# A change to a kernel

A Trainium2 kernel in raw Bass. Each change is traced through the code before it is run; then its result is given, and at the end why.

## The inputs

The reference program's inputs, by name, type and shape:

~~~text
L0_attn_x: float32 [2, 1024, 128]
L0_attn_Wq: float32 [128, 128]
L0_attn_bq: float32 [128]
L0_attn_Wk: float32 [128, 128]
L0_attn_bk: float32 [128]
L0_attn_Wv: float32 [128, 128]
L0_attn_bv: float32 [128]
L0_attn_Wo: float32 [128, 128]
L0_attn_bo: float32 [128]
L0_ffn_w_gate: float32 [352, 128]
L0_ffn_w_up: float32 [352, 128]
L0_ffn_w_down: float32 [128, 352]
~~~

## The kernel

This version passes the check below.

~~~python
from contextlib import ExitStack
import concourse.bass as bass
from concourse import mybir
ALU = mybir.AluOpType
ACT = mybir.ActivationFunctionType
AX = mybir.AxisListType
F32 = mybir.dt.float32
F32R = mybir.dt.float32r
BF16 = mybir.dt.bfloat16
I32 = mybir.dt.int32
P = 128
BLOCK = 16
PER_CHUNK = 4
CHUNK = PER_CHUNK * P
LN_EPS = 1e-5
SCALE_FLOOR = 1e-12
TIE = 1.0 + 2.0 ** -21
SHIFT = 2.0 ** 22
LEAST = 1.5 * 2.0 ** 22
NEG_HIGH, NEG_LOW = -9984.0, -16.0
RSQRT_MAGIC = 1597463007.0
def layer_kernel(nc, x, wq, bq, wk, bk, wv, bv, wo, bo, w_gate, w_up, w_down, out):
    batches, seq, d = x.shape
    inner = w_gate.shape[0]
    tiles = batches * seq // P
    per_batch = seq // P
    chunks = tiles // PER_CHUNK
    k_parts = -(-inner // P)
    padded = k_parts * P
    last_part = inner - (k_parts - 1) * P
    blocks_h = inner // BLOCK
    blocks_x = CHUNK // BLOCK
    e_scale = float(d) ** -0.5
    assert d == P and seq % CHUNK == 0
    x_rows = x.rearrange("b s d -> (b s) d").rearrange("(t p) d -> p t d", p=P)
    out_rows = out.rearrange("b s d -> (b s) d").rearrange("(t p) d -> p t d", p=P)
    order = [0, 1, 2, 3, 4, 7, 6, 8, 5, 9, 15, 10, 14, 11, 13, 12]
    steps = tiles + 3
    qkv_of_step = {0: [("xnT", 1), ("qT", 1)], 1: [("kT", 1), ("vT", 1)], 2: [("v", 1)],
                   3: [("xnT", 2), ("qT", 2)], 4: [("kT", 2), ("vT", 2)], 5: [("v", 2), ("xnT", 3)],
                   6: [("qT", 3), ("kT", 3)], 7: [("vT", 3)], 8: [("v", 3)]}
    low_of_step = {1: ("q", 1), 2: ("k", 1), 4: ("q", 2), 5: ("k", 2), 7: ("q", 3), 8: ("k", 3)}
    layer_norm_of_step = {1: 2, 4: 3}
    quantised_from_step = {1: 0, 2: 3, 3: 7}
    assert tiles == 16 and per_batch == 8 and sorted(order) == list(range(tiles))
    def keys_of(p):
        return order[p] % per_batch + 1
    def halves(p):
        return -(-keys_of(p) // 4)
    def quantised_chunk(i, part):
        return next((c for c, first in quantised_from_step.items() if first + part == i), None)
    fills = [(k, 0) for k in ("xnT", "qT", "kT", "vT", "v", "wgT", "wuT", "xqT")]
    for i in range(steps):
        if 1 <= i <= tiles:
            fills += [(f"pT{h}", i - 1) for h in range(halves(i - 1))]
        if 3 <= i <= tiles + 2:
            fills.append(("down", i - 3))
        if 2 <= i <= tiles + 1:
            fills.append(("hT", i - 2))
        if 1 <= i <= tiles:
            fills.append(("yT", i - 1))
        if i == 1:
            fills.append(("wdT", 0))
        fills += qkv_of_step.get(i, [])
        if quantised_chunk(i, 3) is not None:
            fills.append(("xqT", quantised_chunk(i, 3)))
    place = {key: n for n, key in enumerate(fills)}
    outs_of_step = [[t for t in range(tiles) if min(max(order.index(t) + 2, t + 4), steps - 1) == i] for i in range(steps)]
    out_order = [t for ts in outs_of_step for t in ts]
    with ExitStack() as ctx:
        def sb(name, shape, dt=F32):
            return ctx.enter_context(nc.sbuf_tensor(name, shape, dt))
        def sem(name):
            return ctx.enter_context(nc.semaphore(name))
        x_sb = sb("x_sb", [P, tiles, d])
        wq_sb, wk_sb, wv_sb, wo_sb = (sb(n, [P, d]) for n in ("wq_sb", "wk_sb", "wv_sb", "wo_sb"))
        bq_col, bk_col, bv_col, bq_scaled = (sb(n, [P, 1]) for n in ("bq_col", "bk_col", "bv_col", "bq_scaled"))
        bo_all = sb("bo_all", [P, d])
        w_raw = sb("w_raw", [P, 3, padded])
        w_norm = sb("w_norm", [P, 3, padded])
        w_magic = sb("w_magic", [P, 3, padded], BF16)
        w_q = sb("w_q", [P, 3, padded])
        w_T = sb("w_T", [P, 3, padded])
        w_high, w_low = sb("w_high", [P, 2, padded], F32R), sb("w_low", [P, 2, padded], F32R)
        xq_high, xq_low = sb("xq_high", [P, tiles * P], F32R), sb("xq_low", [P, tiles * P], F32R)
        q_high, q_low = sb("q_high", [P, tiles * P], F32R), sb("q_low", [P, tiles * P], F32R)
        k_high, k_low = sb("k_high", [P, tiles * P], F32R), sb("k_low", [P, tiles * P], F32R)
        w_stat = sb("w_stat", [P, 3, 4, padded // BLOCK])
        ident = sb("ident", [P, P])
        ident_bf = sb("ident_bf", [P, P], BF16)
        mask = sb("mask", [P, 2, P], BF16)
        stats = sb("stats", [P, tiles, 6])
        mean_var = sb("mean_var", [P, tiles, 2])
        neg_mean = sb("neg_mean", [P, tiles])
        var_eps = sb("var_eps", [P, tiles])
        rstd = sb("rstd", [P, 2, tiles])
        newton = sb("newton", [P, 2, tiles])
        xn = sb("xn", [P, tiles * d])
        xn_T = sb("xn_T", [P, 2, CHUNK])
        x_norm = sb("x_norm", [P, tiles * d])
        x_magic = sb("x_magic", [P, tiles * d], BF16)
        xq_T = sb("xq_T", [P, 2, CHUNK])
        x_stat = sb("x_stat", [P, chunks, 4, blocks_x])
        q_T = sb("q_T", [P, tiles * P])
        k_T = sb("k_T", [P, tiles * P])
        v_T = sb("v_T", [P, CHUNK])
        v_sb = sb("v_sb", [P, tiles * d])
        neg_max = sb("neg_max", [P, tiles])
        row_sum = sb("row_sum", [P, tiles])
        row_inv = sb("row_inv", [P, tiles])
        p_sb = sb("p_sb", [P, 2, seq])
        p_T = sb("p_T", [P, 2, seq])
        y_T = sb("y_T", [P, 2, P])
        z_sb = sb("z_sb", [P, tiles, d])
        ffn_sb = sb("ffn_sb", [P, 2, d])
        x_ffn = sb("x_ffn", [P, tiles, d])
        tanh_g = sb("tanh_g", [P, 2, inner])
        gated = sb("gated", [P, 2, inner])
        h_sb = sb("h_sb", [P, 2, inner])
        h_norm = sb("h_norm", [P, 2, inner])
        h_magic = sb("h_magic", [P, 2, inner], BF16)
        h_round = sb("h_round", [P, 2, inner])
        h_q = sb("h_q", [P, 2, padded])
        h_T = sb("h_T", [P, 2, padded])
        h_stat = sb("h_stat", [P, 2, 4, blocks_h])
        scores = ctx.enter_context(nc.psum_tensor("scores", [P, seq], F32))
        gate = ctx.enter_context(nc.psum_tensor("gate", [P, 512], F32))
        up = ctx.enter_context(nc.psum_tensor("up", [P, 512], F32))
        z_ps = ctx.enter_context(nc.psum_tensor("z_ps", [P, 512], F32))
        shared = [ctx.enter_context(nc.psum_tensor(f"shared{n}", [P, 512], F32)) for n in range(3)]
        w_low_done = sem("w_low_done")
        xq_low_done = sem("xq_low_done")
        qk_low_done = sem("qk_low_done")
        x_loaded = [sem(f"x_loaded{c}") for c in range(chunks)]
        ffn_weights_loaded = [sem(f"ffn_weights_loaded{n}") for n in range(3)]
        attn_weights_loaded = sem("attn_weights_loaded")
        bo_loaded = sem("bo_loaded")
        wo_loaded = sem("wo_loaded")
        cleared = sem("cleared")
        rows_cleared = sem("rows_cleared")
        constants_ready = sem("constants_ready")
        bank_filled = sem("bank_filled")
        bank_copied = sem("bank_copied")
        bias_scaled = sem("bias_scaled")
        stats_done = sem("stats_done")
        rstd_steps = sem("rstd_steps")
        xn_done = sem("xn_done")
        rstd_done = sem("rstd_done")
        scores_done = sem("scores_done")
        max_done = sem("max_done")
        exp_done = sem("exp_done")
        sum_inverted = sem("sum_inverted")
        z_done = sem("z_done")
        z_scaled = sem("z_scaled")
        gate_up_done = sem("gate_up_done")
        tanh_done = sem("tanh_done")
        gated_done = sem("gated_done")
        h_done = sem("h_done")
        xffn_done = sem("xffn_done")
        out_done = sem("out_done")
        stored = sem("stored")
        class Quant:
            def __init__(self, kind, src, norm, magic, rounded, q, stat, factor):
                self.src, self.norm, self.magic, self.rounded, self.q, self.stat = src, norm, magic, rounded, q, stat
                self.factor = factor
                self.amax_done = sem(f"{kind}_amax_done")
                self.scales_done = sem(f"{kind}_scales_done")
                self.inverse_done = sem(f"{kind}_inverse_done")
                self.normed_done = sem(f"{kind}_normed_done")
                self.magic_done = sem(f"{kind}_magic_done")
                self.sum_done = sem(f"{kind}_sum_done")
                self.rounded_done = sem(f"{kind}_rounded_done")
                self.quantised_done = sem(f"{kind}_quantised_done")
        def by_block(ap):
            return ap.rearrange("p (b j) -> p b j", j=BLOCK)
        def spread(ap, n):
            return ap.rearrange("p (b o) -> p b o", o=1).to_broadcast([P, n, BLOCK])
        wide = [padded, padded, inner]
        w_quant = Quant("w", [w_raw[:, n, :wide[n]] for n in range(3)], [w_norm[:, n, :wide[n]] for n in range(3)],
                        [w_magic[:, n, :wide[n]] for n in range(3)], [w_norm[:, n, :wide[n]] for n in range(3)],
                        [w_q[:, n, :wide[n]] for n in range(3)],
                        [[w_stat[:, n, k, :wide[n] // BLOCK] for k in range(4)] for n in range(3)], 1.0)
        def of_chunk(t):
            return [t[:, c * CHUNK:(c + 1) * CHUNK] for c in range(chunks)]
        x_quant = Quant("x", of_chunk(xn), of_chunk(x_norm), of_chunk(x_magic), of_chunk(x_norm), of_chunk(x_norm),
                        [[x_stat[:, c, k, :] for k in range(4)] for c in range(chunks)], 1.0)
        h_quant = Quant("h", [h_sb[:, i % 2, :] for i in range(tiles)], [h_norm[:, i % 2, :] for i in range(tiles)],
                        [h_magic[:, i % 2, :] for i in range(tiles)], [h_round[:, i % 2, :] for i in range(tiles)],
                        [h_q[:, i % 2, :inner] for i in range(tiles)],
                        [[h_stat[:, i % 2, k, :] for k in range(4)] for i in range(tiles)], 2.0)
        def tile_cols(t, i):
            return t[:, i * P:(i + 1) * P]
        block = ctx.enter_context(nc.Block())
        @block.sync
        def _(sp):
            for c in range(chunks):
                sp.dma_start(x_sb[:, c * PER_CHUNK:(c + 1) * PER_CHUNK, :],
                             x_rows[:, c * PER_CHUNK:(c + 1) * PER_CHUNK, :]).then_inc(x_loaded[c], 16)
                if c == 0:
                    for t, w in ((wq_sb, wq), (wk_sb, wk), (wv_sb, wv)):
                        sp.dma_start(t[:, :], w).then_inc(attn_weights_loaded, 16)
                    for t, b in ((bq_col, bq), (bk_col, bk), (bv_col, bv)):
                        sp.dma_start(t[:, :], b.rearrange("(p o) -> p o", o=1)).then_inc(attn_weights_loaded, 16)
                    sp.dma_start(wo_sb[:, :], wo).then_inc(wo_loaded, 16)
            sp.dma_start(bo_all[:, :], bo.rearrange("(o n) -> o n", o=1).to_broadcast([P, d])).then_inc(bo_loaded, 16)
            for n, t in enumerate(out_order):
                sp.wait_ge(out_done, n + 1)
                sp.dma_start(out_rows[:, t, :], x_ffn[:, t, :]).then_inc(stored, 16)
            sp.wait_ge(stored, 16 * tiles)
        @block.gpsimd
        def _(pool):
            pool.memset(w_q[:, 2, inner:padded], 0.0).then_inc(cleared, 1)
            pool.memset(h_q[:, :, inner:padded], 0.0).then_inc(cleared, 1)
            pool.memset(ident[:, :], 0.0).then_inc(cleared, 1)
            pool.memset(ident_bf[:, :], 0.0).then_inc(cleared, 1)
            pool.memset(mask[:, :, :], 0.0).then_inc(cleared, 1)
            pool.wait_ge(cleared, 5)
            for t in (ident, ident_bf):
                pool.affine_select(out=t[:, :], in_=t[:, :], compare_op=ALU.not_equal, fill=1.0, base=0,
                                   pattern=[[-1, P]], channel_multiplier=1).then_inc(constants_ready, 1)
            for n, value in enumerate((NEG_HIGH, NEG_LOW)):
                pool.affine_select(out=mask[:, n, :], in_=mask[:, n, :], compare_op=ALU.is_ge, fill=value, base=0,
                                   pattern=[[-1, P]], channel_multiplier=1).then_inc(constants_ready, 1)
            def normalise(q, j):
                pool.wait_ge(q.inverse_done, j + 1)
                if q is h_quant and j >= 2:
                    pool.wait_ge(q.rounded_done, j - 1)
                n = q.stat[j][2].shape[1]
                pool.tensor_tensor(by_block(q.norm[j]), by_block(q.src[j]), spread(q.stat[j][2], n),
                                   ALU.mult).then_inc(q.normed_done, 1)
            def dequantise(q, j):
                pool.wait_ge(q.rounded_done, j + 1)
                if q is h_quant and j >= 2:
                    pool.wait_ge(bank_filled, place[("hT", j - 2)] + 1)
                n = q.stat[j][3].shape[1]
                pool.tensor_tensor(by_block(q.q[j]), by_block(q.rounded[j]), spread(q.stat[j][3], n),
                                   ALU.mult).then_inc(q.quantised_done, 1)
            def add_ffn(i):
                pool.wait_ge(bank_copied, place[("down", i)] + 1)
                pool.tensor_tensor(x_ffn[:, i, :], ffn_sb[:, i % 2, :], x_sb[:, i, :],
                                   ALU.add).then_inc(xffn_done, 1)
            def layer_norm(c):
                pool.wait_ge(rstd_done, 1)
                for t in range(c * PER_CHUNK, (c + 1) * PER_CHUNK):
                    pool.tensor_scalar(tile_cols(xn, t), x_sb[:, t, :], neg_mean[:, t:t + 1], rstd[:, 1, t:t + 1],
                                       ALU.add, ALU.mult).then_inc(xn_done, 1)
            def low_part(low, full, high, key, done):
                pool.wait_ge(bank_copied, place[key] + 1)
                pool.tensor_tensor(low, full, high.bitcast(F32), ALU.subtract).then_inc(done, 1)
            def low_weights(n, key):
                low_part(w_low[:, n, :], w_T[:, n, :], w_high[:, n, :], (key, 0), w_low_done)
            def low_xq(c):
                cols = slice(c * CHUNK, (c + 1) * CHUNK)
                low_part(xq_low[:, cols], xq_T[:, c % 2, :], xq_high[:, cols], ("xqT", c), xq_low_done)
            def low_qk(which, c):
                cols = slice(c * CHUNK, (c + 1) * CHUNK)
                if which == "q":
                    low_part(q_low[:, cols], q_T[:, cols], q_high[:, cols], ("qT", c), qk_low_done)
                else:
                    low_part(k_low[:, cols], k_T[:, cols], k_high[:, cols], ("kT", c), qk_low_done)
            normalise(w_quant, 0)
            normalise(w_quant, 1)
            normalise(x_quant, 0)
            dequantise(w_quant, 0)
            dequantise(w_quant, 1)
            dequantise(x_quant, 0)
            low_qk("q", 0)
            low_qk("k", 0)
            low_weights(0, "wgT")
            low_weights(1, "wuT")
            layer_norm(1)
            low_xq(0)
            normalise(w_quant, 2)
            for i in range(steps):
                if 1 <= i <= tiles:
                    dequantise(h_quant, i - 1)
                if i >= 3:
                    add_ffn(i - 3)
                if i < tiles:
                    normalise(h_quant, i)
                if quantised_chunk(i, 0) is not None:
                    normalise(x_quant, quantised_chunk(i, 0))
                if quantised_chunk(i, 2) is not None:
                    dequantise(x_quant, quantised_chunk(i, 2))
                if i == 0:
                    dequantise(w_quant, 2)
                if quantised_chunk(i, 3) is not None:
                    low_xq(quantised_chunk(i, 3))
                if i in layer_norm_of_step:
                    layer_norm(layer_norm_of_step[i])
                if i in low_of_step:
                    low_qk(*low_of_step[i])
        @block.scalar
        def _(act):
            for n, w in enumerate((w_gate, w_up)):
                whole = (k_parts - 1) * P
                act.dma_start(w_raw[:, n, 0:whole].rearrange("p (t k) -> p t k", k=d),
                              w[0:whole, :].rearrange("(t p) k -> p t k", p=P)).then_inc(ffn_weights_loaded[n], 16)
                act.dma_start(w_raw[0:last_part, n, whole:padded], w[whole:inner, :]).then_inc(ffn_weights_loaded[n], 16)
            act.dma_start(w_raw[:, 2, 0:inner], w_down).then_inc(ffn_weights_loaded[2], 16)
            def empty(key, dst, src=slice(0, CHUNK), func=ACT.Copy, high=None, **kw):
                n = place[key]
                act.wait_ge(bank_filled, n + 1)
                if high is not None:
                    act.activation(high, shared[n % 3][:, src], func, **kw)
                act.activation(dst, shared[n % 3][:, src], func, **kw).then_inc(bank_copied, 1)
            def magic(q, j):
                act.wait_ge(q.normed_done, j + 1)
                if q is h_quant and j >= 2:
                    act.wait_ge(q.rounded_done, j - 1)
                act.activation(q.magic[j], q.norm[j], ACT.Abs, scale=SHIFT).then_inc(q.magic_done, 1)
            def empty_qkv(kind, c):
                cols = slice(c * CHUNK, (c + 1) * CHUNK)
                if kind == "xnT":
                    empty(("xnT", c), xn_T[:, c % 2, :])
                if kind == "qT":
                    empty(("qT", c), q_T[:, cols], func=ACT.Relu, high=q_high[:, cols], bias=bq_scaled[:, :],
                          scale=e_scale)
                if kind == "kT":
                    empty(("kT", c), k_T[:, cols], func=ACT.Relu, high=k_high[:, cols], bias=bk_col[:, :])
                if kind == "vT":
                    empty(("vT", c), v_T[:, :], func=ACT.Relu, bias=bv_col[:, :])
                if kind == "v":
                    empty(("v", c), v_sb[:, cols])
            act.wait_ge(attn_weights_loaded, 16 * 6)
            act.activation(bq_scaled[:, :], bq_col[:, :], ACT.Copy, scale=e_scale).then_inc(bias_scaled, 1)
            act.wait_ge(bias_scaled, 1)
            empty_qkv("xnT", 0)
            magic(w_quant, 0)
            magic(w_quant, 1)
            empty_qkv("qT", 0)
            magic(x_quant, 0)
            empty_qkv("kT", 0)
            empty_qkv("vT", 0)
            empty_qkv("v", 0)
            empty(("wgT", 0), w_T[:, 0, :], slice(0, padded), high=w_high[:, 0, :])
            empty(("wuT", 0), w_T[:, 1, :], slice(0, padded), high=w_high[:, 1, :])
            empty(("xqT", 0), xq_T[:, 0, :], high=xq_high[:, 0:CHUNK])
            for i in range(steps):
                if 1 <= i <= tiles:
                    p = i - 1
                    if p >= 2:
                        act.wait_ge(bank_filled, place[("yT", p - 2)] + 1)
                    for h in range(halves(p)):
                        width = min(keys_of(p) * P - h * 512, 512)
                        empty((f"pT{h}", p), p_T[:, p % 2, h * 512:h * 512 + width], slice(0, width))
                if 3 <= i <= tiles + 2:
                    j = i - 3
                    if j >= 2:
                        act.wait_ge(xffn_done, j - 1)
                    empty(("down", j), ffn_sb[:, j % 2, :], slice(0, P))
                if i < tiles:
                    width = keys_of(i) * P
                    act.wait_ge(max_done, i + 1)
                    if i >= 2:
                        act.wait_ge(bank_filled, place[(f"pT{halves(i - 2) - 1}", i - 2)] + 1)
                    act.activation(p_sb[:, i % 2, :width], scores[:, :width], ACT.Exp, bias=neg_max[:, i:i + 1],
                                   scale=1.0, accum_out=row_sum[:, i:i + 1]).then_inc(exp_done, 1)
                    act.wait_ge(gate_up_done, i + 1)
                    if i >= 2:
                        act.wait_ge(gated_done, i - 1)
                    act.activation(tanh_g[:, i % 2, :], gate[:, :inner], ACT.Tanh, scale=0.5).then_inc(tanh_done, 1)
                if 1 <= i <= tiles:
                    magic(h_quant, i - 1)
                if quantised_chunk(i, 1) is not None:
                    magic(x_quant, quantised_chunk(i, 1))
                if i == 0:
                    magic(w_quant, 2)
                if 2 <= i <= tiles + 1:
                    j = i - 2
                    if j >= 2:
                        act.wait_ge(bank_filled, place[("down", j - 2)] + 1)
                    empty(("hT", j), h_T[:, j % 2, :], slice(0, padded))
                if 1 <= i <= tiles:
                    p = i - 1
                    if p >= 2:
                        act.wait_ge(z_done, p - 1)
                    empty(("yT", p), y_T[:, p % 2, :], slice(0, P))
                if i == 1:
                    empty(("wdT", 0), w_T[:, 2, :], slice(0, padded))
                for kind, c in qkv_of_step.get(i, []):
                    empty_qkv(kind, c)
                if quantised_chunk(i, 3) is not None:
                    c = quantised_chunk(i, 3)
                    cols = slice(c * CHUNK, (c + 1) * CHUNK)
                    if c >= 2:
                        act.wait_ge(xq_low_done, c - 1)
                    empty(("xqT", c), xq_T[:, c % 2, :], high=xq_high[:, cols])
        @block.vector
        def _(dve):
            def block_max(q, j):
                dve.tensor_reduce(q.stat[j][0], by_block(q.src[j]), AX.X, ALU.max,
                                  apply_absolute_value=True).then_inc(q.amax_done, 1)
            def layer_stats(first, last):
                for c in range(first // PER_CHUNK, last // PER_CHUNK):
                    dve.wait_ge(x_loaded[c], 16)
                    for t in range(c * PER_CHUNK, (c + 1) * PER_CHUNK):
                        dve.bn_stats(stats[:, t, :], x_sb[:, t, :]).then_inc(stats_done, 1)
                for t in range(first, last):
                    dve.wait_ge(stats_done, last + first if first == 0 else 2 * first + (last - first))
                    dve.bn_aggr(mean_var[:, t, :], stats[:, t, :]).then_inc(stats_done, 1)
                dve.wait_ge(stats_done, 2 * last)
                base = 0 if first == 0 else 12
                cols = slice(first, last)
                v, half = var_eps[:, cols], newton[:, 0, cols]
                count = [base]
                def then(ins, fill=None):
                    count[0] += 1
                    ins.then_inc(rstd_steps, 1)
                    if fill is not None and first == 0:
                        dve.wait_ge(ffn_weights_loaded[fill], 32 if fill < 2 else 16)
                        block_max(w_quant, fill)
                    dve.wait_ge(rstd_steps, count[0])
                then(dve.tensor_scalar(v, mean_var[:, cols, 1], LN_EPS, None, ALU.add))
                then(dve.tensor_scalar(half.bitcast(I32), v.bitcast(I32), 1, None, ALU.logical_shift_right))
                then(dve.tensor_scalar(rstd[:, 0, cols].bitcast(I32), half.bitcast(I32), -1.0, RSQRT_MAGIC,
                                       ALU.mult, ALU.add))
                for k in range(3):
                    y, new = rstd[:, k % 2, cols], rstd[:, (k + 1) % 2, cols]
                    then(dve.tensor_tensor(newton[:, 0, cols], y, y, ALU.mult), fill=k)
                    then(dve.scalar_tensor_tensor(newton[:, 1, cols], newton[:, 0, cols], -0.5, v, ALU.mult, ALU.mult))
                    then(dve.scalar_tensor_tensor(new, newton[:, 1, cols], 1.5, y, ALU.add, ALU.mult))
                if first > 0:
                    dve.tensor_scalar(neg_mean[:, cols], mean_var[:, cols, 0], -1.0, None,
                                      ALU.mult).then_inc(rstd_done, 1)
            def layer_norm(c):
                for t in range(c * PER_CHUNK, (c + 1) * PER_CHUNK):
                    dve.tensor_scalar(tile_cols(xn, t), x_sb[:, t, :], mean_var[:, t, 0:1], rstd[:, 1, t:t + 1],
                                      ALU.subtract, ALU.mult).then_inc(xn_done, 1)
            def block_scales(q, j):
                amax, larger, inverse, negative = q.stat[j]
                f = q.factor
                dve.wait_ge(q.amax_done, j + 1)
                dve.tensor_scalar(larger, amax, TIE / 6.0, TIE * SCALE_FLOOR * f, ALU.mult,
                                  ALU.max).then_inc(q.scales_done, 1)
                if q is h_quant and j >= 2:
                    dve.wait_ge(q.quantised_done, j - 1)
                dve.tensor_scalar(negative, amax, -1.0 / (6.0 * f), -SCALE_FLOOR, ALU.mult,
                                  ALU.min).then_inc(q.scales_done, 1)
            def block_inverse(q, j):
                dve.wait_ge(q.scales_done, 2 * j + 1)
                dve.reciprocal(q.stat[j][2], q.stat[j][1]).then_inc(q.inverse_done, 1)
            def add_magic(q, j):
                dve.wait_ge(q.magic_done, j + 1)
                if q is h_quant and j >= 2:
                    dve.wait_ge(q.quantised_done, j - 1)
                dve.scalar_tensor_tensor(q.rounded[j], q.magic[j], LEAST, q.norm[j], ALU.max,
                                         ALU.add).then_inc(q.sum_done, 1)
            def take_magic(q, j):
                dve.wait_ge(q.sum_done, j + 1)
                dve.scalar_tensor_tensor(q.rounded[j], q.magic[j], LEAST, q.rounded[j], ALU.max,
                                         ALU.subtract).then_inc(q.rounded_done, 1)
            dve.memset(w_raw[last_part:P, 0:2, (k_parts - 1) * P:padded], 0.0).then_inc(rows_cleared, 1)
            dve.wait_ge(rows_cleared, 1)
            layer_stats(0, PER_CHUNK)
            layer_norm(0)
            block_scales(w_quant, 0)
            block_scales(w_quant, 1)
            block_inverse(w_quant, 0)
            block_inverse(w_quant, 1)
            dve.wait_ge(xn_done, PER_CHUNK)
            block_max(x_quant, 0)
            block_scales(x_quant, 0)
            block_scales(w_quant, 2)
            block_inverse(x_quant, 0)
            block_inverse(w_quant, 2)
            add_magic(w_quant, 0)
            add_magic(w_quant, 1)
            take_magic(w_quant, 0)
            take_magic(w_quant, 1)
            add_magic(x_quant, 0)
            take_magic(x_quant, 0)
            layer_stats(PER_CHUNK, tiles)
            for i in range(steps):
                if 2 <= i <= tiles + 1:
                    p = i - 2
                    dve.reciprocal(row_inv[:, p:p + 1], row_sum[:, p:p + 1]).then_inc(sum_inverted, 1)
                if i < tiles:
                    dve.wait_ge(scores_done, i + 1)
                    dve.tensor_reduce(neg_max[:, i:i + 1], scores[:, :keys_of(i) * P], AX.X, ALU.max,
                                      negate=True).then_inc(max_done, 1)
                if 2 <= i <= tiles + 1:
                    dve.wait_ge(sum_inverted, p + 1)
                    dve.wait_ge(z_done, p + 1)
                    if p == 0:
                        dve.wait_ge(bo_loaded, 16)
                    dve.scalar_tensor_tensor(z_sb[:, order[p], :], z_ps[:, :d], row_inv[:, p:p + 1], bo_all[:, :],
                                             ALU.mult, ALU.add).then_inc(z_scaled, 1)
                for t in outs_of_step[i]:
                    dve.wait_ge(z_scaled, order.index(t) + 1)
                    dve.wait_ge(xffn_done, t + 1)
                    dve.scalar_tensor_tensor(x_ffn[:, t, :], z_sb[:, t, :], 0.0, x_ffn[:, t, :],
                                             ALU.max, ALU.add).then_inc(out_done, 1)
                if i == 0:
                    add_magic(w_quant, 2)
                    take_magic(w_quant, 2)
                if i < tiles:
                    dve.wait_ge(tanh_done, i + 1)
                    dve.scalar_tensor_tensor(gated[:, i % 2, :], tanh_g[:, i % 2, :], 1.0, gate[:, :inner],
                                             ALU.add, ALU.mult).then_inc(gated_done, 1)
                if 1 <= i <= tiles:
                    add_magic(h_quant, i - 1)
                if i < tiles:
                    dve.wait_ge(gated_done, i + 1)
                    if i >= 2:
                        dve.wait_ge(h_quant.normed_done, i - 1)
                    dve.tensor_tensor(h_sb[:, i % 2, :], up[:, :inner], gated[:, i % 2, :],
                                      ALU.mult).then_inc(h_done, 1)
                if 1 <= i <= tiles:
                    take_magic(h_quant, i - 1)
                if quantised_chunk(i, 1) is not None:
                    add_magic(x_quant, quantised_chunk(i, 1))
                if i < tiles:
                    dve.wait_ge(h_done, i + 1)
                    block_max(h_quant, i)
                if quantised_chunk(i, 1) is not None:
                    take_magic(x_quant, quantised_chunk(i, 1))
                c = quantised_chunk(i, 0)
                if c is not None:
                    dve.wait_ge(xn_done, (c + 1) * PER_CHUNK)
                    block_max(x_quant, c)
                if i < tiles:
                    block_scales(h_quant, i)
                if c is not None:
                    block_scales(x_quant, c)
                if i < tiles:
                    block_inverse(h_quant, i)
                if c is not None:
                    block_inverse(x_quant, c)
        @block.tensor
        def _(pe):
            def bank(key):
                n = place[key]
                if n >= 3:
                    pe.wait_ge(bank_copied, n - 2)
                return shared[n % 3]
            def copied(key):
                pe.wait_ge(bank_copied, place[key] + 1)
            def transposes(key, src, parts):
                out_bank = bank(key)
                for k in range(parts):
                    last = pe.transpose(out_bank[:, k * P:(k + 1) * P], src[:, k * P:(k + 1) * P], ident[:, :])
                last.then_inc(bank_filled, 1)
            def split_product(dst, a, a_high, a_low, b, b_high, b_low, split, stop):
                if not split:
                    return pe.matmul(dst, a, b, start=True, stop=stop)
                pe.matmul(dst, a_low, b_high, start=True, stop=False)
                pe.matmul(dst, a_high, b_low, start=False, stop=False)
                return pe.matmul(dst, a_high, b_high, start=False, stop=stop)
            def fill_qkv(kind, c):
                cols = slice(c * CHUNK, (c + 1) * CHUNK)
                if kind == "xnT":
                    pe.wait_ge(xn_done, (c + 1) * PER_CHUNK)
                    transposes(("xnT", c), xn[:, cols], PER_CHUNK)
                elif kind == "v":
                    copied(("vT", c))
                    transposes(("v", c), v_T, PER_CHUNK)
                else:
                    if kind == "qT" and c == 0:
                        pe.wait_ge(attn_weights_loaded, 16 * 6)
                    if kind == "qT":
                        copied(("xnT", c))
                    w = {"qT": wq_sb, "kT": wk_sb, "vT": wv_sb}[kind]
                    pe.matmul(bank((kind, c))[:, :], w[:, :], xn_T[:, c % 2, :], start=True,
                              stop=True).then_inc(bank_filled, 1)
            def fill_xq(c):
                pe.wait_ge(x_quant.quantised_done, c + 1)
                transposes(("xqT", c), x_norm[:, c * CHUNK:(c + 1) * CHUNK], PER_CHUNK)
            pe.wait_ge(constants_ready, 4)
            def fill_weights(key, n):
                pe.wait_ge(w_quant.quantised_done, n + 1)
                transposes((key, 0), w_q[:, n, :], k_parts)
            for kind in ("xnT", "qT", "kT", "vT", "v"):
                fill_qkv(kind, 0)
            fill_weights("wgT", 0)
            fill_weights("wuT", 1)
            fill_xq(0)
            for i in range(steps):
                if 1 <= i <= tiles:
                    p = i - 1
                    pe.wait_ge(exp_done, p + 1)
                    for h in range(halves(p)):
                        transposes((f"pT{h}", p), p_sb[:, p % 2, h * 512:(h + 1) * 512], min(keys_of(p) - 4 * h, 4))
                if 2 <= i <= tiles + 1:
                    p = i - 2
                    copied(("yT", p))
                    if p == 0:
                        pe.wait_ge(wo_loaded, 16)
                    if p >= 1:
                        pe.wait_ge(z_scaled, p)
                    pe.matmul(z_ps[:, :d], y_T[:, p % 2, :], wo_sb[:, :], start=True, stop=True).then_inc(z_done, 1)
                if 3 <= i <= tiles + 2:
                    j = i - 3
                    copied(("wdT", 0))
                    copied(("hT", j))
                    down_bank = bank(("down", j))
                    for k in range(k_parts):
                        rows = P if k < k_parts - 1 else last_part
                        mm = pe.matmul(down_bank[:, :d], h_T[:rows, j % 2, k * P:(k + 1) * P],
                                       w_T[:rows, 2, k * P:(k + 1) * P], start=(k == 0), stop=(k == k_parts - 1))
                    mm.then_inc(bank_filled, 1)
                if i < tiles:
                    t, width = order[i], keys_of(i) * P
                    copied(("kT", t // PER_CHUNK))
                    if width > P:
                        pe.wait_ge(qk_low_done, 2 * (t // PER_CHUNK + 1))
                    if i >= 1:
                        pe.wait_ge(exp_done, i)
                    for h in range(halves(i)):
                        end = min(width, (h + 1) * 512)
                        first_key = t // per_batch * seq
                        keys = slice(first_key + h * 512, first_key + end)
                        split_product(scores[:, h * 512:end], tile_cols(q_T, t), tile_cols(q_high, t),
                                      tile_cols(q_low, t), k_T[:, keys], k_high[:, keys], k_low[:, keys],
                                      end - h * 512 >= 2 * P, h < halves(i) - 1)
                    diagonal = scores[:, width - P:width]
                    pe.matmul(diagonal, ident_bf[:, :], mask[:, 0, :], start=False, stop=False)
                    pe.matmul(diagonal, ident_bf[:, :], mask[:, 1, :], start=False, stop=True).then_inc(scores_done, 1)
                    copied(("wuT", 0))
                    copied(("xqT", i // PER_CHUNK))
                    if i >= 1:
                        pe.wait_ge(h_done, i)
                    split = i not in (0, PER_CHUNK)
                    if split:
                        pe.wait_ge(w_low_done, 2)
                        pe.wait_ge(xq_low_done, i // PER_CHUNK + 1)
                    for n, dst in enumerate((gate, up)):
                        mm = split_product(dst[:, :inner], xq_T[:, i // PER_CHUNK % 2, :P], tile_cols(xq_high, i),
                                           tile_cols(xq_low, i), w_T[:, n, :inner], w_high[:, n, :inner],
                                           w_low[:, n, :inner], split, True)
                    mm.then_inc(gate_up_done, 1)
                if 2 <= i <= tiles + 1:
                    j = i - 2
                    pe.wait_ge(h_quant.quantised_done, j + 1)
                    transposes(("hT", j), h_q[:, j % 2, :], k_parts)
                if 1 <= i <= tiles:
                    p = i - 1
                    copied((f"pT{halves(p) - 1}", p))
                    copied(("v", order[p] // PER_CHUNK))
                    y_bank = bank(("yT", p))
                    for k in range(keys_of(p)):
                        mm = pe.matmul(y_bank[:, :P], tile_cols(v_sb, order[p] // per_batch * per_batch + k),
                                       p_T[:, p % 2, k * P:(k + 1) * P], start=(k == 0), stop=(k == keys_of(p) - 1))
                    mm.then_inc(bank_filled, 1)
                if i == 1:
                    fill_weights("wdT", 2)
                for kind, c in qkv_of_step.get(i, []):
                    fill_qkv(kind, c)
                if quantised_chunk(i, 3) is not None:
                    fill_xq(quantised_chunk(i, 3))
_INS = ['L0_attn_x', 'L0_attn_Wq', 'L0_attn_bq', 'L0_attn_Wk', 'L0_attn_bk', 'L0_attn_Wv', 'L0_attn_bv',
        'L0_attn_Wo', 'L0_attn_bo', 'L0_ffn_w_gate', 'L0_ffn_w_up', 'L0_ffn_w_down']
def kernel(**inputs):
    import numpy as _np
    import concourse.bacc as _bacc
    from concourse import mybir as _mybir
    from concourse.bass_utils import run_bass_kernel_spmd as _run
    nc = _bacc.Bacc("TRN2", target_bir_lowering=False, num_devices=1)
    arrays, args = {}, []
    for name in _INS:
        a = _np.ascontiguousarray(inputs[name])
        arrays[f"in_{name}_dram"] = a
        args.append(nc.dram_tensor(f"in_{name}_dram", a.shape, _mybir.dt.from_np(a.dtype), kind="ExternalInput").ap())
    x = inputs['L0_attn_x']
    args.append(nc.dram_tensor("out_0_dram", tuple(x.shape), _mybir.dt.from_np(_np.dtype('float32')),
                               kind="ExternalOutput").ap())
    layer_kernel(nc, *args)
    r = _run(nc, [arrays], core_ids=[0])
    return r.results[0]["out_0_dram"]
~~~

## The check

Each version is built for the chip and then run in the instruction-level simulator with its race detector on. The run must end, and the outputs must be finite and agree with the reference within bounds. A version can fail by a data race, a semaphore race, a deadlock, NaN or inf, wrong values, a read of memory that it has not written, or a refusal by the build. The simulator fills memory that was never written with NaN and refuses most reads of bytes that still belong to an earlier tile.

## Change 1, to the kernel above

~~~diff
--- before.py
+++ after.py
@@ -19,6 +19,8 @@
 LEAST = 1.5 * 2.0 ** 22
 NEG_HIGH, NEG_LOW = -9984.0, -16.0
 RSQRT_MAGIC = 1597463007.0
+NEG = 10000.0
+SAFE_SCORE = 9800.0
 def layer_kernel(nc, x, wq, bq, wk, bk, wv, bv, wo, bo, w_gate, w_up, w_down, out):
     batches, seq, d = x.shape
     inner = w_gate.shape[0]
@@ -39,6 +41,7 @@
     qkv_of_step = {0: [("xnT", 1), ("qT", 1)], 1: [("kT", 1), ("vT", 1)], 2: [("v", 1)],
                    3: [("xnT", 2), ("qT", 2)], 4: [("kT", 2), ("vT", 2)], 5: [("v", 2), ("xnT", 3)],
                    6: [("qT", 3), ("kT", 3)], 7: [("vT", 3)], 8: [("v", 3)]}
+    bound_of_step = {9: [("gram", 0)], 10: [("bound", 0)]}
     low_of_step = {1: ("q", 1), 2: ("k", 1), 4: ("q", 2), 5: ("k", 2), 7: ("q", 3), 8: ("k", 3)}
     layer_norm_of_step = {1: 2, 4: 3}
     quantised_from_step = {1: 0, 2: 3, 3: 7}
@@ -64,6 +67,7 @@
         fills += qkv_of_step.get(i, [])
         if quantised_chunk(i, 3) is not None:
             fills.append(("xqT", quantised_chunk(i, 3)))
+        fills += bound_of_step.get(i, [])
     place = {key: n for n, key in enumerate(fills)}
     outs_of_step = [[t for t in range(tiles) if min(max(order.index(t) + 2, t + 4), steps - 1) == i] for i in range(steps)]
     out_order = [t for ts in outs_of_step for t in ts]
@@ -72,6 +76,13 @@
             return ctx.enter_context(nc.sbuf_tensor(name, shape, dt))
         def sem(name):
             return ctx.enter_context(nc.semaphore(name))
+        ones = sb("ones", [P, P])
+        squares = sb("squares", [P, 2, P])
+        bound_parts = sb("bound_parts", [P, 4])
+        bound_sums = sb("bound_sums", [P, 4])
+        bound = sb("bound", [P, 4])
+        scores_safe = sb("scores_safe", [P, 1], I32)
+        q_now = sb("q_now", [P, P])
         x_sb = sb("x_sb", [P, tiles, d])
         wq_sb, wk_sb, wv_sb, wo_sb = (sb(n, [P, d]) for n in ("wq_sb", "wk_sb", "wv_sb", "wo_sb"))
         bq_col, bk_col, bv_col, bq_scaled = (sb(n, [P, 1]) for n in ("bq_col", "bk_col", "bv_col", "bq_scaled"))
@@ -158,6 +169,26 @@
         h_done = sem("h_done")
         xffn_done = sem("xffn_done")
         out_done = sem("out_done")
+        ones_ready = sem("ones_ready")
+        gram_squared = sem("gram_squared")
+        bias_squared = sem("bias_squared")
+        bound_steps = sem("bound_steps")
+        all_cleared = sem("all_cleared")
+        all_mask_ready = sem("all_mask_ready")
+        all_q_ready = sem("all_q_ready")
+        all_scores_done = sem("all_scores_done")
+        all_masked = sem("all_masked")
+        all_max_done = sem("all_max_done")
+        all_exp_done = sem("all_exp_done")
+        all_p_turned = sem("all_p_turned")
+        all_p_copied = sem("all_p_copied")
+        all_y_done = sem("all_y_done")
+        all_y_copied = sem("all_y_copied")
+        all_z_done = sem("all_z_done")
+        all_inverted = sem("all_inverted")
+        all_z_scaled = sem("all_z_scaled")
+        all_out_done = sem("all_out_done")
+        all_stored = sem("all_stored")
         stored = sem("stored")
         class Quant:
             def __init__(self, kind, src, norm, magic, rounded, q, stat, factor):
@@ -190,6 +221,18 @@
                         [[h_stat[:, i % 2, k, :] for k in range(4)] for i in range(tiles)], 2.0)
         def tile_cols(t, i):
             return t[:, i * P:(i + 1) * P]
+        all_mask = x_norm[:, 0:2 * seq - P]
+        assert 2 * seq - P <= tiles * d
+        def redo_all(engine, program):
+            engine.wait_ge(bound_steps, 5)
+            safe = engine.value_load(scores_safe[0:1, 0:1])
+            with engine.If(safe < 1):
+                engine.wait_ge(stored, 16 * tiles)
+                program()
+        def redo_tiles(engine, one_tile):
+            for batch in range(batches):
+                with engine.Fori(0, per_batch) as t:
+                    one_tile(batch, t, t + batch * per_batch)
         block = ctx.enter_context(nc.Block())
         @block.sync
         def _(sp):
@@ -205,7 +248,7 @@
             sp.dma_start(bo_all[:, :], bo.rearrange("(o n) -> o n", o=1).to_broadcast([P, d])).then_inc(bo_loaded, 16)
             for n, t in enumerate(out_order):
                 sp.wait_ge(out_done, n + 1)
-                sp.dma_start(out_rows[:, t, :], x_ffn[:, t, :]).then_inc(stored, 16)
+                sp.dma_start(out_rows[:, t, :], z_sb[:, t, :]).then_inc(stored, 16)
             sp.wait_ge(stored, 16 * tiles)
         @block.gpsimd
         def _(pool):
@@ -215,6 +258,25 @@
             pool.memset(ident_bf[:, :], 0.0).then_inc(cleared, 1)
             pool.memset(mask[:, :, :], 0.0).then_inc(cleared, 1)
             pool.wait_ge(cleared, 5)
+            def bound_scores():
+                from_weights, from_bias = 1.001 * 1.25 ** 3 * d ** 2, 5.0 ** 3
+                pool.wait_ge(bank_copied, place[("bound", 0)] + 1)
+                b4, both = bound[:, 0:2], bound_sums[:, 0:2]
+                pool.tensor_tensor(b4, bound_sums[:, 2:4], bound_sums[:, 2:4], ALU.mult).then_inc(bound_steps, 1)
+                pool.wait_ge(bound_steps, 1)
+                pool.tensor_scalar(b4, b4, from_bias / from_weights, None, ALU.mult).then_inc(bound_steps, 1)
+                pool.wait_ge(bound_steps, 2)
+                pool.tensor_tensor(b4, b4, both, ALU.add).then_inc(bound_steps, 1)
+                pool.wait_ge(bound_steps, 3)
+                pool.tensor_tensor(bound[:, 2:3], bound[:, 0:1], bound[:, 1:2], ALU.mult).then_inc(bound_steps, 1)
+                pool.wait_ge(bound_steps, 4)
+                pool.tensor_scalar(scores_safe[:, :], bound[:, 2:3], (SAFE_SCORE / e_scale) ** 4 / from_weights ** 2, None,
+                                   ALU.is_le).then_inc(bound_steps, 1)
+            def pool_redo():
+                pool.memset(all_mask[:, :], 0.0).then_inc(all_cleared, 1)
+                pool.wait_ge(all_cleared, 1)
+                pool.affine_select(out=all_mask[:, :], in_=all_mask[:, :], compare_op=ALU.is_ge, fill=-NEG, base=seq - P,
+                                   pattern=[[-1, 2 * seq - P]], channel_multiplier=1).then_inc(all_mask_ready, 1)
             for t in (ident, ident_bf):
                 pool.affine_select(out=t[:, :], in_=t[:, :], compare_op=ALU.not_equal, fill=1.0, base=0,
                                    pattern=[[-1, P]], channel_multiplier=1).then_inc(constants_ready, 1)
@@ -258,6 +320,7 @@
                     low_part(q_low[:, cols], q_T[:, cols], q_high[:, cols], ("qT", c), qk_low_done)
                 else:
                     low_part(k_low[:, cols], k_T[:, cols], k_high[:, cols], ("kT", c), qk_low_done)
+            pool.memset(ones[:, :], 1.0).then_inc(ones_ready, 1)
             normalise(w_quant, 0)
             normalise(w_quant, 1)
             normalise(x_quant, 0)
@@ -290,6 +353,12 @@
                     layer_norm(layer_norm_of_step[i])
                 if i in low_of_step:
                     low_qk(*low_of_step[i])
+                if ("gram", 0) in bound_of_step.get(i, []):
+                    pool.tensor_tensor(bound_parts[:, 2:3], bq_col[:, :], bq_col[:, :], ALU.mult).then_inc(bias_squared, 1)
+                    pool.tensor_tensor(bound_parts[:, 3:4], bk_col[:, :], bk_col[:, :], ALU.mult).then_inc(bias_squared, 1)
+                if i == steps - 6:
+                    bound_scores()
+            redo_all(pool, pool_redo)
         @block.scalar
         def _(act):
             for n, w in enumerate((w_gate, w_up)):
@@ -386,6 +455,32 @@
                     if c >= 2:
                         act.wait_ge(xq_low_done, c - 1)
                     empty(("xqT", c), xq_T[:, c % 2, :], high=xq_high[:, cols])
+                for key in bound_of_step.get(i, []):
+                    if key == ("gram", 0):
+                        n = place[key]
+                        act.wait_ge(bank_filled, n + 1)
+                        act.activation(squares[:, 0, :], shared[n % 3][:, 0:P], ACT.Square,
+                                       accum_out=bound_parts[:, 0:1]).then_inc(gram_squared, 1)
+                        act.activation(squares[:, 1, :], shared[n % 3][:, P:2 * P], ACT.Square,
+                                       accum_out=bound_parts[:, 1:2]).then_inc(bank_copied, 1)
+                    else:
+                        empty(key, bound_sums[:, :], slice(0, 4))
+            def act_tile(batch, t, n):
+                act.activation(q_now[:, :], q_T[:, bass.ds(n * P, P)], ACT.Copy).then_inc(all_q_ready, 1)
+                act.wait_ge(all_max_done, n + 1)
+                act.activation(p_sb[:, 1, :], p_sb[:, 0, :], ACT.Exp, bias=neg_max[:, 0:1], scale=1.0,
+                               accum_out=row_sum[:, 0:1]).then_inc(all_exp_done, 1)
+                act.wait_ge(all_p_turned, n + 1)
+                for h in range(seq // 512):
+                    act.activation(p_T[:, 0, h * 512:(h + 1) * 512], shared[h][:, :], ACT.Copy).then_inc(all_p_copied, 1)
+                act.wait_ge(all_y_done, n + 1)
+                act.activation(y_T[:, 0, :], shared[2][:, 0:P], ACT.Copy).then_inc(all_y_copied, 1)
+                act.wait_ge(all_out_done, n + 1)
+                act.dma_start(out_rows[:, bass.ds(n, 1), :], z_sb[:, bass.ds(n, 1), :]).then_inc(all_stored, 16)
+            def act_redo():
+                redo_tiles(act, act_tile)
+                act.wait_ge(all_stored, 16 * tiles)
+            redo_all(act, act_redo)
         @block.vector
         def _(dve):
             def block_max(q, j):
@@ -489,7 +584,7 @@
                 for t in outs_of_step[i]:
                     dve.wait_ge(z_scaled, order.index(t) + 1)
                     dve.wait_ge(xffn_done, t + 1)
-                    dve.scalar_tensor_tensor(x_ffn[:, t, :], z_sb[:, t, :], 0.0, x_ffn[:, t, :],
+                    dve.scalar_tensor_tensor(z_sb[:, t, :], z_sb[:, t, :], 0.0, x_ffn[:, t, :],
                                              ALU.max, ALU.add).then_inc(out_done, 1)
                 if i == 0:
                     add_magic(w_quant, 2)
@@ -527,6 +622,25 @@
                     block_inverse(h_quant, i)
                 if c is not None:
                     block_inverse(x_quant, c)
+            def dve_tile(batch, t, n):
+                dve.wait_ge(all_scores_done, n + 1)
+                dve.tensor_tensor(p_sb[:, 0, :], scores[:, :], all_mask[:, bass.ds(seq - P - t * P, seq)],
+                                  ALU.add).then_inc(all_masked, 1)
+                dve.wait_ge(all_masked, n + 1)
+                dve.tensor_reduce(neg_max[:, 0:1], p_sb[:, 0, :], AX.X, ALU.max, negate=True).then_inc(all_max_done, 1)
+                dve.wait_ge(all_exp_done, n + 1)
+                dve.reciprocal(row_inv[:, 0:1], row_sum[:, 0:1]).then_inc(all_inverted, 1)
+                dve.wait_ge(all_inverted, n + 1)
+                dve.wait_ge(all_z_done, n + 1)
+                dve.scalar_tensor_tensor(squares[:, 0, :], z_ps[:, :d], row_inv[:, 0:1], bo_all[:, :],
+                                         ALU.mult, ALU.add).then_inc(all_z_scaled, 1)
+                dve.wait_ge(all_z_scaled, n + 1)
+                dve.scalar_tensor_tensor(z_sb[:, bass.ds(n, 1), :], squares[:, 0:1, :], 0.0, x_ffn[:, bass.ds(n, 1), :],
+                                         ALU.max, ALU.add).then_inc(all_out_done, 1)
+            def dve_redo():
+                dve.wait_ge(all_mask_ready, 1)
+                redo_tiles(dve, dve_tile)
+            redo_all(dve, dve_redo)
         @block.tensor
         def _(pe):
             def bank(key):
@@ -648,6 +762,37 @@
                     fill_qkv(kind, c)
                 if quantised_chunk(i, 3) is not None:
                     fill_xq(quantised_chunk(i, 3))
+                for key in bound_of_step.get(i, []):
+                    if key == ("gram", 0):
+                        gram_bank = bank(key)
+                        pe.matmul(gram_bank[:, 0:P], wq_sb[:, :], wq_sb[:, :], start=True, stop=True)
+                        pe.matmul(gram_bank[:, P:2 * P], wk_sb[:, :], wk_sb[:, :], start=True, stop=True).then_inc(bank_filled, 1)
+                    else:
+                        pe.wait_ge(gram_squared, 1)
+                        copied(("gram", 0))
+                        pe.wait_ge(bias_squared, 2)
+                        pe.wait_ge(ones_ready, 1)
+                        pe.matmul(bank(key)[:, 0:4], ones[:, :], bound_parts[:, :], start=True,
+                                  stop=True).then_inc(bank_filled, 1)
+            def pe_tile(batch, t, n):
+                pe.wait_ge(all_q_ready, n + 1)
+                for h in range(seq // 512):
+                    keys = slice(batch * seq + h * 512, batch * seq + (h + 1) * 512)
+                    mm = pe.matmul(scores[:, h * 512:(h + 1) * 512], q_now[:, :], k_T[:, keys], start=True, stop=True)
+                mm.then_inc(all_scores_done, 1)
+                pe.wait_ge(all_exp_done, n + 1)
+                for k in range(per_batch):
+                    turned = pe.transpose(shared[k // 4][:, k % 4 * P:(k % 4 + 1) * P], p_sb[:, 1, k * P:(k + 1) * P],
+                                          ident[:, :])
+                turned.then_inc(all_p_turned, 1)
+                pe.wait_ge(all_p_copied, seq // 512 * (n + 1))
+                for k in range(per_batch):
+                    mm = pe.matmul(shared[2][:, :P], tile_cols(v_sb, batch * per_batch + k),
+                                   p_T[:, 0, k * P:(k + 1) * P], start=(k == 0), stop=(k == per_batch - 1))
+                mm.then_inc(all_y_done, 1)
+                pe.wait_ge(all_y_copied, n + 1)
+                pe.matmul(z_ps[:, :d], y_T[:, 0, :], wo_sb[:, :], start=True, stop=True).then_inc(all_z_done, 1)
+            redo_all(pe, lambda: redo_tiles(pe, pe_tile))
 _INS = ['L0_attn_x', 'L0_attn_Wq', 'L0_attn_bq', 'L0_attn_Wk', 'L0_attn_bk', 'L0_attn_Wv', 'L0_attn_bv',
         'L0_attn_Wo', 'L0_attn_bo', 'L0_ffn_w_gate', 'L0_ffn_w_up', 'L0_ffn_w_down']
 def kernel(**inputs):
~~~

### Trace

1. The hunks in order:
 - Constants `NEG`, `SAFE_SCORE`.
 - `bound_of_step` puts ("gram",0) in step 9 and ("bound",0) in step 10. `fills` gets both after xqT.
 - Seven SBUF tensors: `ones`, `squares`, `bound_parts`, `bound_sums`, `bound`, `scores_safe`, `q_now`. Twenty semaphores.
 - `all_mask` aliases `x_norm`. Helpers `redo_all` and `redo_tiles`.
 - The SP store source moves from `x_ffn` to `z_sb`.
 - Pool: `bound_scores`, `pool_redo`, a memset of `ones`, bias squares at step 9, the bound at step 13, a redo.
 - ACT: two Square passes, one copy, a redo with output DMAs.
 - DVE: the final sum now writes `z_sb`; a redo.
 - PE: two gram matmuls, one matmul by ones, a redo.

2. Space. The passing code bounds the shape: `last_part` starts a partition slice, and `inner` divides by 16. With inner 352 and padded 384, bytes per partition are as follows. x_sb, projections, columns and bo_all: 10768. Five w buffers: 20736. w_high/w_low: 6144. Six high/low buffers: 49152. w_stat: 1152. ident, ident_bf and mask: 1280. LN statistics: 896. xn through x_stat: 30720. q_T, k_T, v_T, v_sb: 26624. neg_max, row_sum, row_inv: 192. p_sb through x_ffn: 34816. The h group: 22336. The sum is 204816. The new tensors add 512+1024+16+16+16+4+512 = 2100, giving 206916. The Trainium skill's SBUF page gives about 208 KiB usable, 212992 bytes. It fits with about 6000 bytes to spare. PSUM stays at 2+1+1+1+3 = 8 banks.

3. In step 9 no xqT is filled, since part 3 falls at 3, 6 and 10; gram comes last. In step 10 `fills` has xqT 3, then bound. PE runs `fill_xq` and then the new loop; ACT empties xqT and then runs its new loop. The orders agree. `bank(key)` waits `bank_copied >= n - 2`, which is the release of fill n-3 in the same bank. For gram, ACT increments `bank_copied` only on the second Square; ACT is strict FIFO, and one increment per fill is kept.

4. Gram matmuls. `gram_bank[:, 0:P]` and `[:, P:2 * P]` both have `start=True` in one bank. The second clears the bits of the first. The PSUM page states that bits are cleared, not data, and no later matmul adds to the first half. The values stand. wq_sb and wk_sb are covered by PE's earlier `pe.wait_ge(attn_weights_loaded, 16 * 6)`.

5. Who writes `bound_parts`? Columns 0 and 1 come from ACT accumulator outputs; columns 2 and 3 from Pool at step 9. PE waits `gram_squared >= 1`, `copied(("gram", 0))`, `bias_squared >= 2` and `ones_ready >= 1`. All four columns and `ones` are written and ordered. Each semaphore has a single incrementing engine, so no wait is met by mixed increments.

6. Does Pool read `bq_col` and `bk_col` before their DMA lands? Pool has no direct wait. But `low_qk("q", 0)` waited for `bank_copied` of qT 0, which ACT issues only after its own wait of 96 on `attn_weights_loaded`. The chain orders the loads before step 9.

7. Can the step 10 wait on `bias_squared` close a cycle? Pool reaches the squares after `dequantise(h_quant, 8)`, `add_ffn(6)`, `normalise(h_quant, 9)` and `dequantise(x_quant, 3)`. They need gate/up of tile 9 and h products, all issued by PE in step 9 or before. None needs the step 10 tail of PE. ACT's gram pass needs PE's step 9 tail only. No cycle.

8. Bound arithmetic. Step 13 waits for the bound copy, place+1. Then each dependent Pool instruction waits: counts 1, 2, 3, 4, and the fifth increment belongs to `scores_safe`. `bound_sums` 0:4 is fully written, by ACT from the 4-column matmul. `bound` 0:2 is written first, then 2:3 before its read. All operands are in SBUF, legal for Pool. The int32 output of a comparison is 0 or 1.

9. Which way does the branch go? from_weights = 1.001·1.953·16384, about 32030; the threshold is (9800·11.31)^4/from_weights², about 1.47e11, within fp32. With weights of deviation 1/sqrt(128), each squared Frobenius norm is near 256 and the product near 65500: safe. Unit-deviation weights would give about 1.8e13 and take the branch, so the redo needs a trace as well.

10. The register load. Each of Pool, ACT, DVE and PE waits `bound_steps >= 5` before `value_load`, so the written word is complete. SP has no redo and only waits for `stored`. The legality of `value_load` on PE, and of `If` and `Fori` there, is not shown by the printed lines; the Trainium skill does not say. The same goes for the dynamic wait values.

11. The output move. DVE writes `z_sb[:, order[p], :]` with `z_scaled`; the output sum waits `z_scaled >= order.index(t)+1` and `xffn_done >= t+1`, then writes `z_sb[:, t, :]` in place, elementwise. SP waits `out_done >= n+1` in `out_order` and reads `z_sb` of the same t. Nothing writes this slice again before the `stored` total of 256. `x_ffn` now keeps ffn + x, which the redo reads.

12. Redo, mask. `all_mask` is [P, 1920] inside x_norm's 2048 columns. The offset seq-P-t*P runs 896, 768, …, 0 for t 0..7; 896+1024 = 1920, in bounds. The predicate p - col + 896 at col = 896 - tP + k is p + tP - k, which is causal. Pool waits for `stored` of 256 before the memset; by then the old readers of x_norm are done, and the DVE waits `all_mask_ready`.

13. Redo, tile n=0: ACT fills q_now, PE writes scores, DVE masks into p_sb[0] and reduces, ACT exponentiates to p_sb[1], PE transposes into shared[0] and shared[1], ACT copies twice (`all_p_copied` 2), PE makes y in shared[2], ACT copies, PE makes z, DVE finishes and ACT stores. For n=1 ACT overwrites q_now only after `all_out_done >= 1`, which follows every read. A middle tile n=8 starts batch 1 with n = t + 8 and keys from 1024; v tiles begin at 8. The last, n=15, waits 16 and `all_p_copied` 32. `all_stored` reaches 256. At entry the `stored` wait puts the main path behind p_sb, p_T, y_T and the banks. Nothing collides.

14. Shapes of the last DVE op: z_sb [P,1,128], squares[:, 0:1, :] [P,1,128], x_ffn [P,1,128]; they agree. `z_ps` is its only PSUM operand in the op before. `squares` is waited through `all_z_scaled`.

15. Weighing. No first-met fault was found. The riskiest new access is the `z_sb` read by the store after an in-place DVE write, closed by `sp.wait_ge(out_done, n + 1)`; next is the PE read of `bound_parts`, closed by its waits in step 5. The remaining doubt is a builder refusal of the dynamic branch code. The forecast is a pass.

Verdict before the run: it passes the check (chance of passing: 86 in 100).

### Result

The version passed the check.

## Why change 1 passed

A near version failed with a data race:

~~~text
PsumBankConflict: PSUM bank conflict (core 0): PE WRITE(shared2) and the earlier Activation READ(shared2) both use PSUM bank 7, partitions 0-31, and nothing orders them: the earlier instruction is Activation instruction #130 and engine PE is only synchronized with Activation instructions through #129.
Prior Instruction I-636 : ACT Activation wait:S[bank_filled]>=69 out=[dt.float32@bound_sums_set:[[4, 128], [1, 4]]] in=[dt.float32@shared2_set:[[512, 128], [1, 4]], 0, 1, 0] func=ActivationFunctionType.Copy  update:S[bank_copied]++1
[cut]
~~~

From that version to this one:

~~~diff
--- before.py
+++ after.py
@@ -65,7 +65,8 @@
         if i == 1:
             fills.append(("wdT", 0))
-        fills += qkv_of_step.get(i, []) + bound_of_step.get(i, [])
+        fills += qkv_of_step.get(i, [])
         if quantised_chunk(i, 3) is not None:
             fills.append(("xqT", quantised_chunk(i, 3)))
+        fills += bound_of_step.get(i, [])
     place = {key: n for n, key in enumerate(fills)}
     outs_of_step = [[t for t in range(tiles) if min(max(order.index(t) + 2, t + 4), steps - 1) == i] for i in range(steps)]
~~~

It holds because `place` must list the fills in the order in which PE issues them. In step 10 PE runs `fill_xq(3)` and then the bound matmul, and ACT empties in the same order. `fills += bound_of_step.get(i, [])`, after the xqT append, gives xqT 3 place 68 and bound place 69.

The near version added the bound before xqT: bound 68 (`shared[2]`), xqT 69. The message's `bank_filled>=69` fits place 68. ACT still copied xqT as the 69th copy and bound as the 70th. The next fill of `shared[2]` is place 71, `pT1` of step 11, and `pe.wait_ge(bank_copied, n - 2)` asks for 69. That proves xqT was copied, not bound, so PE is synchronized only through #129 while #130 reads the bank. The message names the pair of engines and the bank; that the write is `pT1` is likely.

With the fixed order, copy 69 is xqT, the fill in `shared[2]`. The deciding rule, one count per fill in issue order, is in the code. The PSUM page's rule that two engines may not be in one bank and quadrant at once makes the conflict real on a chip; that is not run.

The trace in hindsight. The forecast was right. Step 3 decided it: `fills` has "xqT 3, then bound", PE and ACT follow that order, and `bank(key)` waits for fill n-3. Step 15 names the `z_sb` store as riskiest, though the near run broke on the order that step 3 had closed. Recounted: 2100 added bytes, twenty semaphores, a total of 206916, and a threshold near 1.47e11 all stand.

Step 9 rests on guessed weight scales. The result settles step 10's doubt about a builder refusal of the branch code. It does not show that the redo branch was entered, so its body may be not run.

To carry over. When a new fill joins a bank rotation whose waits come from a precomputed list, compare its position in the list with the issue order on the filling and emptying engines, above all in a step that also holds another optional fill.
